# A change to a kernel

A Trainium2 kernel in raw Bass for eight cores. Each change is traced through the code before it is run; then its result is given, and at the end why.

## The inputs

From the reference program:

~~~python
kernel_name = 'mk_xattn_seq_d2_seqx_r8_94ce6d'
~~~

The reference program's inputs, by name, type and shape, before any split over the cores:

~~~text
x: float32 [4, 256, 256]
ctx_2048: float32 [4, 256, 256]
mask_BxS2_bf1: bool [4, 256]
L0_xattn_Wq: float32 [256, 256]
L0_xattn_Wk: float32 [256, 256]
L0_xattn_Wv: float32 [256, 256]
L0_xattn_Wo: float32 [256, 256]
L0_xattn_ln_gamma: float32 [256]
L0_xattn_ln_beta: float32 [256]
L0_xattn_gate: float32 [1]
L1_xattn_ln1_scale: float32 [256]
L1_xattn_ln1_offset: float32 [256]
L1_xattn_wq1: float32 [256, 2048]
L1_xattn_bq1: float32 [2048]
L1_xattn_wk1: float32 [256, 2048]
L1_xattn_bk1: float32 [2048]
L1_xattn_wv1: float32 [256, 2048]
L1_xattn_bv1: float32 [2048]
L1_xattn_wo1: float32 [2048, 256]
L1_xattn_bo1: float32 [256]
L1_xattn_bias_k1: float32 [1, 1, 16, 128]
L1_xattn_bias_v1: float32 [1, 1, 16, 128]
L1_xattn_ln2_scale: float32 [256]
L1_xattn_ln2_offset: float32 [256]
L1_xattn_wq2: float32 [256, 2048]
L1_xattn_bq2: float32 [2048]
L1_xattn_wk2: float32 [256, 2048]
L1_xattn_bk2: float32 [2048]
L1_xattn_wv2: float32 [256, 2048]
L1_xattn_bv2: float32 [2048]
L1_xattn_wo2: float32 [2048, 256]
L1_xattn_bo2: float32 [256]
L1_xattn_bias_k2: float32 [1, 1, 16, 128]
L1_xattn_bias_v2: float32 [1, 1, 16, 128]
L1_xattn_ln_mlp_scale: float32 [256]
L1_xattn_ln_mlp_offset: float32 [256]
L1_xattn_w_fc1: float32 [256, 1024]
L1_xattn_b_fc1: float32 [1024]
L1_xattn_w_fc2: float32 [1024, 256]
L1_xattn_b_fc2: float32 [256]
~~~

## The kernel

This version passes the check below. Parts that the changes do not touch are left out, as marked.

~~~python
from contextlib import ExitStack
import numpy as np
import concourse.bass as bass
from concourse import mybir
from concourse.alu_op_type import AluOpType as ALU
ACT = mybir.ActivationFunctionType
F32 = mybir.dt.float32
F32R = mybir.dt.float32r
U8 = mybir.dt.uint8
AX_X = mybir.AxisListType.X
P = 128
CORES = 8
BATCH, SEQ, HID = 4, 256, 256
QH = BATCH * SEQ // CORES // P
assert QH == 1
KT = HID // P
TT = SEQ // P
HEADS = 16
EPS = 1e-5
HD0 = HID // HEADS
SLOT0 = 32
HT0 = P // HD0
G0_PAIR = SLOT0 // HD0
HG0 = P // SLOT0
NG0 = HEADS // HG0
SCALE0 = float(HD0) ** -0.5
LAYERS = 2
HD = 128
SCALE = float(HD) ** -0.5
QUAD = 4
QW = QUAD * HD
QUADS = LAYERS * HEADS // QUAD
LQ = HEADS // QUAD
PAIRS = LAYERS * HEADS // 2
LP = HEADS // 2
TOK = SEQ + 1
KW = SEQ + 2
FF = 1024
FT = FF // P
WARM_UP = 10
VSLOTS = 4
PT_SLOTS = 4
WSLOTS = 2
COPIES = 8
W2_AT, W2_PARTS = 10, 4
C_LN = 0
NORMS = 4
C_GATE = C_LN + NORMS * 2 * KT
C_B1 = C_GATE + 1
C_OWN = C_B1 + FT
C_FIRST = C_OWN + G0_PAIR
C_BQ = C_FIRST
C_BK = C_BQ + LAYERS * HEADS
C_BIASK = C_BK + LAYERS * HEADS
C_BIASV = C_BIASK + LAYERS * HEADS
C_END = C_BIASV + LAYERS * HEADS
G0 = HEADS // 2
V, K, Q, A = "V", "K", "Q", "A"
GATED_FILL = {1: [(K, 0)], 2: [(K, 1)], 3: [(V, 0, 0)], 4: [(V, 0, 1)], 5: [(V, 1, 0)], 6: [(V, 1, 1)], 7: [(K, 2)],
              8: [(K, 3)], 9: [(V, 2, 0)]}
END_FILL = [
    {"transposes": [], "values": [(V, 2, 1)], "output": [(V, 3, 0), (V, 3, 1)], "norm": [(K, 4)], "queries": [(K, 5)]},
    {"transposes": [(K, 10)], "values": [(V, 5, 1)], "output": [(V, 6, 0), (K, 11)], "norm": [(K, 12)],
     "queries": [(K, 13)]},
]
STEP_FILL = {
    0: [(K, 6)], 1: [(K, 7)], 2: [(K, 8)], 3: [], 4: [(K, 9)], 5: [(V, 4, 0)], 6: [(V, 4, 1)], 7: [(V, 5, 0)],
    8: [(V, 6, 1)], 9: [], 10: [], 11: [], 12: [(K, 14)], 13: [(K, 15)], 14: [(V, 7, 0)], 15: [(V, 7, 1)],
}
BETA_AT = {2: -6, 3: -5, 4: 0, 5: 1, 6: 7, 7: 9}
GATED_AT = -(G0 + 3)
ACT_HI = {-12: [(K, 0, 0), (K, 0, 1)], -10: [(V, 0, 0), (V, 0, 1)], -9: [(V, 1, 0)], -8: [(V, 1, 1)],
          -7: [(K, 1, 0), (K, 1, 1)], -6: [(V, 2, 0), (V, 2, 1)], -5: [(K, 2, 0), (K, 2, 1)],
          -4: [(V, 3, 0)], -3: [(V, 3, 1)], -1: [(K, 3, 0), (K, 3, 1)],
          0: [(K, 4, 0), (K, 4, 1)], 1: [(V, 4, 0)], 2: [(V, 4, 1)], 3: [(V, 5, 0), (V, 5, 1)],
          4: [(K, 5, 0), (K, 5, 1)], 5: [(K, 6, 0), (K, 6, 1)], 6: [(V, 6, 0), (V, 6, 1)],
          8: [(K, 7, 0)], 9: [(K, 7, 1)], 10: [(V, 7, 0)], 11: [(V, 7, 1)]}
POOL_LO = {-12: [(K, 0, 0)], -10: [(V, 0, 0), (V, 0, 1)], -9: [(V, 1, 0)],
           -8: [(V, 1, 1)], -7: [(K, 1, 0), (K, 1, 1)], -6: [(V, 2, 0), (V, 2, 1)],
           -5: [(K, 2, 0), (K, 2, 1)], -4: [(V, 3, 0)], -3: [(V, 3, 1)], -1: [(K, 3, 0), (K, 3, 1)],
           0: [(K, 4, 0), (K, 4, 1)], 1: [(V, 4, 0)], 2: [(V, 4, 1)], 3: [(V, 5, 0), (V, 5, 1)],
           4: [(K, 5, 0), (K, 5, 1)], 5: [(K, 6, 0), (K, 6, 1)], 6: [(V, 6, 0), (V, 6, 1)],
           8: [(K, 7, 0)], 9: [(K, 7, 1)], 10: [(V, 7, 0)], 11: [(V, 7, 1)]}
def projection_order():
    order = ["Q0", "LN0", "K0"]
    for k in range(G0 + 2):
        order += GATED_FILL.get(k, [])
    for l in range(LAYERS):
        first, end = l * LP, END_FILL[l]
        order += end["transposes"] + end["values"] + end["output"] + end["norm"]
        order += [(Q, first)] + end["queries"] + [(Q, first + 1)]
        for p in range(first, first + LP):
            order += STEP_FILL[p]
            if p + 2 < first + LP:
                order.append((Q, p + 2))
    order += [(A, PAIRS - 1)] + [("F", i) for i in range(FT // 2)]
    return order
RING = projection_order()
RING_AT = {item: i for i, item in enumerate(RING)}
RING_BANKS = 3
def build_program(nc, x_rows, x_t, ctx_rows, ctx_t, mask_rows, cols, ident_in, w0q, w0k, w0v, w0o,
                  wv, wk, wq, wo, bv_rows, out_rows, w1, w2, out):
    with ExitStack() as ctx:
        def sb(name, shape, dt=F32, on=ctx):
            return on.enter_context(nc.sbuf_tensor(name, shape, dt))
        def sem(name):
            return ctx.enter_context(nc.semaphore(name))
        sc = ctx.enter_context(nc.psum_tensor("sc", [P, 2, 512], F32))
        pt_ps = ctx.enter_context(nc.psum_tensor("pt_ps", [P, 512], F32))
        a_ps = ctx.enter_context(nc.psum_tensor("a_ps", [P, 512], F32))
        o_ps = ctx.enter_context(nc.psum_tensor("o_ps", [P, 512], F32))
        ring = [ctx.enter_context(nc.psum_tensor(f"ring{i}", [P, 512], F32)) for i in range(RING_BANKS)]
        def ring_bank(item):
            return ring[RING_AT[item] % RING_BANKS]
        prm = sb("prm", [P, C_END])
        ident = sb("ident", [P, P])
        x = sb("x", [P, HID])
        xb = sb("xb", [P, HID])
        xn = sb("xn", [P, HID])
        zero, eps = sb("zero", [P, P]), sb("eps", [P, 1])
        hT = sb("hT", [P, KT, P])
        rows_b = sb("rows_b", [P, LAYERS + 1, HID])
        ln_st, ln_mv = sb("ln_st", [P, TT, 6]), sb("ln_mv", [P, TT, 2])
        ln_sd, ln_rstd = sb("ln_sd", [P, TT]), sb("ln_rstd", [P, TT])
        ctxH, ctxL = sb("ctxH", [P, KT, SEQ], F32R), sb("ctxL", [P, KT, SEQ], F32R)
        unread = sb("unread", [P, 2 * NORMS])
        told = sb("told", [P, 2])
        nb, sm, rs = sb("nb", [P, 2, 2]), sb("sm", [P, 2, 2]), sb("rs", [P, 2, 2])
        pr = sb("pr", [P, 2, 2, KW])
        pt = sb("pt", [P, PT_SLOTS, 512])
        wv_raw, wk_raw, wq_raw = [sb(n, [P, 2, KT * QW]) for n in ("wv_raw", "wk_raw", "wq_raw")]
        wo_raw = sb("wo_raw", [P, 2, QUAD * HID])
        wvH, wvL = sb("wvH", [P, WSLOTS, KT, QW], F32R), sb("wvL", [P, WSLOTS, KT, QW], F32R)
        wkH, wkL = sb("wkH", [P, WSLOTS, KT, QW], F32R), sb("wkL", [P, WSLOTS, KT, QW], F32R)
        woH, woL = sb("woH", [P, 2, QUAD, HID], F32R), sb("woL", [P, 2, QUAD, HID], F32R)
        bv_s, beta_s = sb("bv_s", [QUADS, 2, QW]), sb("beta_s", [QUADS, QW])
        beta = sb("beta", [P, 2, QW])
        beta_rows = nc.dram_tensor("beta_rows", (QUADS, COPIES, QW), F32).ap()
        kb_d = sb("kb_d", [P, LAYERS * HEADS])
        kb_s = sb("kb_s", [P, LAYERS * HEADS])
        kbH, kbL = sb("kbH", [P, LAYERS * HEADS], F32R), sb("kbL", [P, LAYERS * HEADS], F32R)
        qH, qL = sb("qH", [P, 2, 2, P], F32R), sb("qL", [P, 2, 2, P], F32R)
        kH, kL = sb("kH", [P, VSLOTS, QUAD, KW], F32R), sb("kL", [P, VSLOTS, QUAD, KW], F32R)
        v = sb("v", [P, VSLOTS, TT, QW])
        a_last = sb("a_last", [P, 2, P])
        aH, aL = sb("aH", [P, 2, 2, P], F32R), sb("aL", [P, 2, 2, P], F32R)
        gated = ctx.enter_context(ExitStack())
        rows_in = gated.enter_context(ExitStack())
        c_rows, c_n = sb("c_rows", [P, TT, HID], F32, rows_in), sb("c_n", [P, TT, HID], F32, rows_in)
        rows_in.close()
        s0 = sb("s0", [P, 2, 2, SEQ], F32, gated)
        xt = sb("xt", [P, KT, P], F32, gated)
        anT = sb("anT", [P, KT, SEQ], F32, gated)
        w0q_s, w0k_s, w0v_s = [sb(n, [P, KT, HID], F32, gated) for n in ("w0q_s", "w0k_s", "w0v_s")]
        w0o_s = sb("w0o_s", [P, NG0, HID], F32, gated)
        q0mH, q0mL = [sb(n, [P, G0_PAIR, KT * P], F32R, gated) for n in ("q0mH", "q0mL")]
        k0H, k0L = [sb(n, [P, KT, SEQ], F32R, gated) for n in ("k0H", "k0L")]
        v0p = sb("v0p", [P, TT, HEADS, SLOT0], F32, gated)
        mask8, maskb = sb("mask8", [P, SEQ], U8, gated), sb("maskb", [P, SEQ], F32, gated)
        a0 = sb("a0", [P, NG0, P], F32, gated)
        gated.close()
        w1_s = sb("w1_s", [P, KT, FF])
        w2_s, w2H, w2L = sb("w2_s", [P, FT, HID]), sb("w2H", [P, FT, HID], F32R), sb("w2L", [P, FT, HID], F32R)
        gel = wq_raw[:, 0].rearrange("p (f q) -> p f q", q=P)
        gelH, gelL = [t[:, 0].rearrange("p k (f q) -> p (k f) q", q=P) for t in (wvH, wvL)]
        res = sb("res", [P, HID])
        d_w0q, d_first, d_prm, d_w0k, d_w0v, d_w0o = [
            sem("d_" + n) for n in ("w0q", "first", "prm", "w0k", "w0v", "w0o")]
        d_crows = [sem(f"d_crows{t}") for t in range(TT)]
        c_dev, c_rs = sem("c_dev"), sem("c_rs")
        d_mask, d_x, d_rows, d_w1, d_w2, d_out = [
            sem("d_" + n) for n in ("mask", "x", "rows", "w1", "w2", "out")]
        ident_in_place, c_tr, x_tr, x_cp = [sem(n) for n in ("ident_in_place", "c_tr", "x_tr", "x_cp")]
        d_wv, d_wk, d_wq, d_beta = [[sem(f"d_{n}{i}") for i in range(2)] for n in ("wv", "wk", "wq", "beta")]
        d_bv, d_rows_out, d_wk_first = sem("d_bv"), sem("d_rows_out"), sem("d_wk_first")
        d_wo = [[sem(f"d_wo{i}{h}") for h in range(2)] for i in range(2)]
        c_hi, c_lo = sem("c_hi"), sem("c_lo")
        wv_hi, wv_lo, wk_hi, wk_lo = [
            [sem(f"{n}{i}") for i in range(WSLOTS)] for n in ("wv_hi", "wv_lo", "wk_hi", "wk_lo")]
        wo_hi, wo_lo = sem("wo_hi"), sem("wo_lo")
        beta_done, kb_diff, kb_scaled, kb_hi, kb_lo, kb_in = [
            sem(n) for n in ("beta_done", "kb_diff", "kb_scaled", "kb_hi", "kb_lo", "kb_in")]
        ln_stat, ln_agg, ln_dev, ln_rs, ln_xn, ln_tr, ln_aff = [
            sem(n) for n in ("ln_stat", "ln_agg", "ln_dev", "ln_rs", "ln_xn", "ln_tr", "ln_aff")]
        consts, last_aff = sem("consts"), sem("last_aff")
        q0_mm, q0m_hi, q0m_lo, k0_mm, k0_hi, k0_lo, v0_mm, v0_zero, v0_cp = [
            sem(n) for n in ("q0_mm", "q0m_hi", "q0m_lo", "k0_mm", "k0_hi", "k0_lo",
                             "v0_mm", "v0_zero", "v0_cp")]
        mask_s, mask_ready, gate_t, a0_cp, o0_mm = [
            sem(n) for n in ("mask_s", "mask_ready", "gate_t", "a0_cp", "o0_mm")]
        s_mm, s_max, s_exp, s_rs, s_norm, t_mm, pt_cp, pv_mm = [
            sem(n) for n in ("s_mm", "s_max", "s_exp", "s_rs", "s_norm", "t_mm", "pt_cp", "pv_mm")]
        a_hi, a_lo, o_mm, x_add, xb_add = [sem(n) for n in ("a_hi", "a_lo", "o_mm", "x_add", "xb_add")]
        q_mm, q_hi, q_lo, k_mm, k_hi, k_lo, v_mm, v_add = [
            sem(n) for n in ("q_mm", "q_hi", "q_lo", "k_mm", "k_hi", "k_lo", "v_mm", "v_add")]
        f1_mm, f1_gelu, w2_hi, w2_lo, gel_hi, gel_lo, f2_mm, f2_add = [
            sem(n) for n in ("f1_mm", "f1_gelu", "w2_hi", "w2_lo", "gel_hi", "gel_lo", "f2_mm", "f2_add")]
        as_f32 = lambda ap: ap.bitcast(F32)
        def w2_part(tile, i):
            f = FT // W2_PARTS
            return tile[:, i * f:(i + 1) * f, :]
        def context_bank(kt):
            return (ring_bank("LN0"), pt_ps)[kt]
        def gated_head(k, h):
            return k // 2 * HG0 + k % 2 + 2 * h
        def three_passes(pe, dst, lhs, rhs, first, last):
            pe.matmul(dst, lhs[0], rhs[0], start=first, stop=False)
            pe.matmul(dst, lhs[0], rhs[1], start=False, stop=False)
            return pe.matmul(dst, lhs[1], rhs[0], start=False, stop=last)
        def released(item):
            if item == "Q0":
                return q0m_lo, G0_PAIR
            if item == "LN0":
                return ln_aff, KT
            if item == "K0":
                return k0_lo, KT
            if item[0] == A:
                return a_hi, 2 * PAIRS
            if item[0] == "F":
                return f1_gelu, 2 * item[1] + 2
            if item[0] == V:
                return v_add, item[1] * TT + item[2] + 1
            return (k_lo, item[1] + 1) if item[0] == K else (q_lo, 2 * item[1] + 2)
        def split_count(n, halves):
            return n // WSLOTS * 2 + halves
        def heads_bank(p, h):
            hh = h if p == PAIRS - 1 else p % 2 * 2 + h
            return (ring_bank((A, p)) if p == PAIRS - 1 else a_ps)[:, hh * P:(hh + 1) * P]
        def half(ap, h):
            return ap[:, h * 512:(h + 1) * 512]
        def flat(ap):
            return ap.rearrange("p a b -> p (a b)")
        block = ctx.enter_context(nc.Block())
        @block.sync
        def _(sp):
            def load_wv(n):
                if n >= 2:
                    sp.wait_ge(wv_hi[(n - 2) % WSLOTS], split_count(n - 2, 2))
                    sp.wait_ge(wv_lo[(n - 2) % WSLOTS], split_count(n - 2, 2))
                sp.dma_start(wv_raw[:, n % 2, :], wv[n]).then_inc(d_wv[n % 2], 16)
            def load_wk(n):
                if n >= 2:
                    sp.wait_ge(wk_hi[(n - 2) % WSLOTS], split_count(n - 2, 2))
                    sp.wait_ge(wk_lo[(n - 2) % WSLOTS], split_count(n - 2, 2))
                sp.dma_start(wk_raw[:, n % 2, :], wk[n]).then_inc(d_wk[n % 2], 16)
            def load_beta(n):
                if n >= 2:
                    sp.wait_ge(v_add, TT * (n - 2) + TT)
                if n == 0:
                    sp.wait_ge(d_rows_out, 16)
                src = beta_rows[n]
                spread = bass.AP(tensor=src.tensor, offset=src.offset, ap=[[QW, COPIES], [0, P // COPIES], [1, QW]])
                sp.dma_start(beta[:, n % 2, :], spread).then_inc(d_beta[n % 2], 16)
            def load_wq(n):
                if n >= 2:
                    sp.wait_ge(q_mm, 2 * (n - 2) + 2)
                sp.dma_start(wq_raw[:, n % 2, :], wq[n]).then_inc(d_wq[n % 2], 16)
            def load_wo(n, h):
                if n >= 2:
                    sp.wait_ge(wo_hi, 2 * (n - 2) + h + 1)
                    sp.wait_ge(wo_lo, 2 * (n - 2) + h + 1)
                sp.dma_start(half(wo_raw[:, n % 2], h), half(wo[n], h)).then_inc(d_wo[n % 2][h], 16)
            def load_rows():
                sp.dma_start(flat(rows_b[:, :, :]), bass.AP(tensor=out_rows.tensor, offset=out_rows.offset,
                                                            ap=[[0, P], [1, (LAYERS + 1) * HID]])).then_inc(d_rows, 16)
            def load_w1():
                sp.wait_ge(x_add, 1)
                sp.dma_start(flat(w1_s[:, :, :]), w1).then_inc(d_w1, 16)
            def load_w2():
                sp.wait_ge(x_add, 1)
                sp.dma_start(flat(w2_s[:, :, :]), w2).then_inc(d_w2, 16)
            for t in range(TT):
                sp.dma_start(c_rows[:, t, :], ctx_rows[:, t * HID:(t + 1) * HID]).then_inc(d_crows[t], 16)
            sp.dma_start(x[:, :], x_rows).then_inc(d_x, 16)
            sp.dma_start(flat(w0q_s[:, :, :]), w0q).then_inc(d_w0q, 16)
            sp.dma_start(prm[:, 0:C_FIRST], cols[:, 0:C_FIRST]).then_inc(d_first, 16)
            sp.dma_start(flat(w0k_s[:, :, :]), w0k).then_inc(d_w0k, 16)
            sp.dma_start(prm[:, C_FIRST:C_END], cols[:, C_FIRST:C_END]).then_inc(d_prm, 16)
            sp.dma_start(mask8[:, :], mask_rows).then_inc(d_mask, 16)
            sp.dma_start(flat(w0v_s[:, :, :]), w0v).then_inc(d_w0v, 16)
            sp.dma_start(half(wk_raw[:, 0, :], 0), half(wk[0], 0)).then_inc(d_wk_first, 16)
            sp.dma_start(half(wk_raw[:, 0, :], 1), half(wk[0], 1)).then_inc(d_wk[0], 16)
            sp.wait_ge(beta_done, 1)
            sp.dma_start(beta_rows, beta_s[:, :].unsqueeze(1).to_broadcast([QUADS, COPIES, QW])).then_inc(d_rows_out, 16)
            load_wv(0)
            load_wv(1)
            load_beta(0)
            load_wk(1)
            sp.dma_start(flat(w0o_s[:, :, :]), w0o).then_inc(d_w0o, 16)
            load_beta(1)
            done_at = {item[:2]: step for step in sorted(POOL_LO) for item in POOL_LO[step]}
            later = [(max(2 * (n - 2) + h, n + h - 2), load_wo, n, h) for n in range(1, QUADS) for h in range(2)]
            for n in range(2, QUADS):
                later += [(done_at[V, n - 2], load_wv, n), (BETA_AT[n], load_beta, n),
                          (done_at[K, n - 2], load_wk, n), (2 * (n - 2) - 1, load_wq, n)]
            later += [(-8, load_wq, 0), (-6, load_wq, 1), (-5, load_wo, 0, 0), (-5, load_wo, 0, 1)]
            later += [(5, load_w2), (7, load_w1), (-4.5, load_rows)]
            for step, load, *quad in sorted(later, key=lambda entry: entry[0]):
                load(*quad)
            sp.wait_ge(f2_add, 1)
            sp.dma_start(out, res[:, :]).then_inc(d_out, 16)
            sp.wait_ge(d_out, 16)
        @block.tensor
        def _(pe):
            def take_bank(item):
                i = RING_AT[item]
                if i >= RING_BANKS:
                    pe.wait_ge(*released(RING[i - RING_BANKS]))
                return ring_bank(item)
            def norm_transposes(i):
                pe.wait_ge(ln_xn, TT + i)
                for kt in range(KT):
                    mm = pe.transpose(pt_ps[:, kt * P:(kt + 1) * P], xn[:, kt * P:(kt + 1) * P], ident[:, :])
                mm.then_inc(ln_tr, 1)
            def last_transposes():
                for kt in range(KT):
                    pe.wait_ge(ln_xn, TT + NORMS - 1 + kt)
                    pe.transpose((pt_ps, a_ps)[kt][:, 0:P], xn[:, kt * P:(kt + 1) * P], ident[:, :]).then_inc(ln_tr, 1)
            def project_v(n, tt):
                dst = take_bank((V, n, tt))
                pe.wait_ge(wv_lo[n % WSLOTS], split_count(n, 2))
                for kt in range(KT):
                    t = slice(tt * P, (tt + 1) * P)
                    w = n % WSLOTS
                    mm = three_passes(pe, dst[:, :], (ctxH[:, kt, t], ctxL[:, kt, t]),
                                      (wvH[:, w, kt, :], wvL[:, w, kt, :]), kt == 0, kt == KT - 1)
                mm.then_inc(v_mm, 1)
            def project_k(p):
                dst = take_bank((K, p))
                n = p // 2
                pe.wait_ge(wk_lo[n % WSLOTS], split_count(n, 2))
                for h in range(2):
                    for kt in range(KT):
                        c = (p % 2 * 2 + h) * HD
                        mm = three_passes(pe, dst[:, h * SEQ:(h + 1) * SEQ],
                                          (wkH[:, n % WSLOTS, kt, c:c + HD], wkL[:, n % WSLOTS, kt, c:c + HD]),
                                          (ctxH[:, kt, :], ctxL[:, kt, :]), kt == 0, kt == KT - 1)
                mm.then_inc(k_mm, 1)
            def project_q(p):
                dst = take_bank((Q, p))
                n = p // 2
                pe.wait_ge(d_wq[n % 2], 16 * (n // 2 + 1))
                pe.wait_ge(ln_aff, KT * (p // LP + 2))
                for h in range(2):
                    for kt in range(KT):
                        c = kt * QW + (p % 2 * 2 + h) * HD
                        mm = pe.matmul(dst[:, h * P:(h + 1) * P], wq_raw[:, n % 2, c:c + HD], hT[:, kt, :],
                                       start=kt == 0, stop=kt == KT - 1)
                mm.then_inc(q_mm, 1)
            def fill(items):
                for item in items:
                    if item[0] == V:
                        project_v(*item[1:])
                    else:
                        project_k(*item[1:])
            def keep_warm(products):
                for _ in range(products):
                    pe.matmul(sc[:, 0, 0:P], zero[:, :], zero[:, :], start=True, stop=True)
            pe.wait_ge(consts, 1)
            keep_warm(WARM_UP - 3)
            pe.wait_ge(ident_in_place, 1)
            for tt in range(TT):
                pe.wait_ge(d_crows[tt], 16)
                for kt in range(KT):
                    c = kt * SEQ + tt * P
                    mm = pe.transpose(o_ps[:, c:c + P], c_rows[:, tt, kt * P:(kt + 1) * P], ident[:, :])
            mm.then_inc(c_tr, 1)
            keep_warm(3)
            pe.wait_ge(d_x, 16)
            for kt in range(KT):
                mm = pe.transpose(sc[:, 1, kt * P:(kt + 1) * P], x[:, kt * P:(kt + 1) * P], ident[:, :])
            mm.then_inc(x_tr, 1)
            keep_warm(2)
            for tt in range(TT):
                pe.wait_ge(ln_xn, tt + 1)
                for kt in range(KT):
                    mm = pe.transpose(context_bank(kt)[:, tt * P:(tt + 1) * P], c_n[:, tt, kt * P:(kt + 1) * P],
                                      ident[:, :])
            mm.then_inc(ln_tr, 1)
            keep_warm(1)
            pe.wait_ge(x_cp, 1)
            pe.wait_ge(d_w0q, 16)
            for t in range(KT):
                for kt in range(KT):
                    mm = pe.matmul(ring_bank("Q0")[:, t * P:(t + 1) * P], w0q_s[:, kt, t * P:(t + 1) * P],
                                   xt[:, kt, :], start=kt == 0, stop=kt == KT - 1)
            mm.then_inc(q0_mm, 1)
            def gated_keys(t):
                if t == 0:
                    keep_warm(1)
                    pe.wait_ge(d_w0k, 16)
                    pe.wait_ge(ln_aff, KT)
                else:
                    pe.wait_ge(k0_lo, t)
                for kt in range(KT):
                    mm = pe.matmul(ring_bank("K0")[:, t * SEQ:(t + 1) * SEQ], w0k_s[:, kt, t * P:(t + 1) * P],
                                   anT[:, kt, :], start=kt == 0, stop=kt == KT - 1)
                mm.then_inc(k0_mm, 1)
            def gated_rows(tt):
                pe.wait_ge(d_w0v, 16)
                for kt in range(KT):
                    mm = pe.matmul(a_ps[:, tt * HID:(tt + 1) * HID], anT[:, kt, tt * P:(tt + 1) * P],
                                   w0v_s[:, kt, :], start=kt == 0, stop=kt == KT - 1)
                if tt == TT - 1:
                    mm.then_inc(v0_mm, 1)
            def transposes(s):
                pe.wait_ge(s_norm, s + 1)
                if s >= 1:
                    pe.wait_ge(pt_cp, s)
                for h in range(2):
                    for tt in range(TT):
                        c = (h * TT + tt) * P
                        mm = pe.transpose(pt_ps[:, c:c + P], pr[:, s % 2, h, tt * P:(tt + 1) * P], ident[:, :])
                mm.then_inc(t_mm, 1)
            def gated_scores(k):
# ... lines 416 to 421 left out
                passes = (q0mH, k0H), (q0mH, k0L), (q0mL, k0H)
                for i, (q0, k0) in enumerate(passes):
                    for h in range(2):
                        r = gated_head(k, h) % HT0 // G0_PAIR * SLOT0
# ... lines 426 to 442 left out
            def gated_output(g):
                if g == 0:
                    pe.wait_ge(d_w0o, 16)
                    pe.wait_ge(c_lo, 1)
                pe.wait_ge(a0_cp, g + 1)
                mm = pe.matmul(o_ps[:, 0:HID], a0[:, g, :], w0o_s[:, g, :], start=g == 0, stop=g == NG0 - 1)
                if g == NG0 - 1:
                    mm.then_inc(o0_mm, 1)
# ... lines 451 to 554 left out
            output(p - 3)
            pe.wait_ge(xb_add, LAYERS)
            pe.matmul(o_ps[:, 0:HID], ident[:, :], xb[:, :], start=False, stop=False)
            transposes(G0 + p)
            values(p - 1)
            output(p - 2)
            values(p)
            output(p - 1)
            output(p)
            keep_warm(9)
            last_transposes()
            keep_warm(1)
            pe.wait_ge(d_w1, 16)
            first_two = [(0, 0), (2, 0), (0, 1), (2, 1)]
            for f, kt in first_two + [(f, kt) for f in (1, 3, 4, 5, 6, 7) for kt in range(KT)]:
                i, j = f // 2, f % 2
                if j == 0 and kt == 0:
                    take_bank(("F", i))
                if f == 0:
                    if kt == 0:
                        pe.wait_ge(ln_aff, KT * (NORMS - 1) + 1)
                    else:
                        pe.wait_ge(last_aff, 1)
                mm = pe.matmul(ring_bank(("F", i))[:, j * P:(j + 1) * P], w1_s[:, kt, f * P:(f + 1) * P], hT[:, kt, :],
                               start=kt == 0, stop=kt == KT - 1)
                if j == 1 and kt == KT - 1:
                    mm.then_inc(f1_mm, 1)
            pe.wait_ge(w2_lo, W2_PARTS)
            pe.wait_ge(xb_add, LAYERS + 1)
            for f in range(FT):
                pe.wait_ge(gel_lo, f // 2 + 1)
                mm = three_passes(pe, o_ps[:, 0:HID], (gelH[:, f, :], gelL[:, f, :]), (w2H[:, f, :], w2L[:, f, :]),
                                  f == 0, f == FT - 1)
            mm.then_inc(f2_mm, 1)
        @block.scalar
        def _(act):
            def norm_affine(i, kt, dst, src):
                act.wait_ge(ln_tr, i + 1)
                c = C_LN + i * 2 * KT + kt
                act.activation(dst, src, ACT.Identity, bias=prm[:, c + KT:c + KT + 1],
                               scale=prm[:, c:c + 1]).then_inc(ln_aff, 1)
            def gated_keys_hi(t):
                act.wait_ge(k0_mm, t + 1)
                act.activation(k0H[:, t, :], ring_bank("K0")[:, t * SEQ:(t + 1) * SEQ], ACT.Copy).then_inc(k0_hi, 1)
            def load_table(func, i):
                act.activation(unread[:, i:i + 1], eps[:, :], func)
            def norm_deviation(i):
                act.wait_ge(ln_agg, TT + i)
                act.activation(ln_sd[:, 0:1], ln_mv[:, 0:1, 1], ACT.Sqrt,
                               bias=eps[:, :]).then_inc(ln_dev, 1)
            def splits_hi(step):
                for kind, n, h in ACT_HI.get(step, []):
                    raw, hi, loaded, done, used = {
                        V: (wv_raw, wvH, d_wv, wv_hi, v_mm), K: (wk_raw, wkH, d_wk, wk_hi, k_mm)}[kind]
                    if (kind, n, h) == (K, 0, 0):
                        act.wait_ge(d_wk_first, 16)
                    else:
                        act.wait_ge(loaded[n % 2], 16 * (n // 2 + 1))
                    if n >= WSLOTS:
                        act.wait_ge(used, 2 * (n - WSLOTS) + 2)
                    act.activation(half(flat(hi[:, n % WSLOTS]), h), half(raw[:, n % 2, :], h),
                                   ACT.Copy).then_inc(done[n % WSLOTS], 1)
            def exponentials(s, src, scale, width):
                act.wait_ge(s_max, s + 1)
                if s >= 2:
                    act.wait_ge(t_mm, s - 1)
                    act.wait_ge(s_rs, s - 1)
                for h in range(2):
                    e = act.activation(pr[:, s % 2, h, 0:width], src[:, h, 0:width], ACT.Exp,
                                       bias=nb[:, s % 2, h:h + 1], scale=scale, accum_out=sm[:, s % 2, h:h + 1])
                e.then_inc(s_exp, 1)
            def copy_transposed(s):
                act.wait_ge(t_mm, s + 1)
                if s >= PT_SLOTS:
                    act.wait_ge(pv_mm, s - PT_SLOTS + 1)
                act.activation(pt[:, s % PT_SLOTS, :], pt_ps[:, :], ACT.Copy).then_inc(pt_cp, 1)
            def key_hi(p):
                act.wait_ge(k_mm, p + 1)
                n = p // 2
                if n >= VSLOTS:
                    act.wait_ge(s_mm, G0 + 2 * (n - VSLOTS) + 2)
                act.activation(kH[:, n % VSLOTS, p % 2 * 2:p % 2 * 2 + 2, 0:SEQ],
                               ring_bank((K, p))[:, :].rearrange("p (h t) -> p h t", h=2),
                               ACT.Copy, scale=SCALE).then_inc(k_hi, 1)
            def query_hi(p):
                act.wait_ge(q_mm, p + 1)
                if p >= 2:
                    act.wait_ge(s_mm, G0 + p - 1)
                for h in range(2):
                    c = C_BQ + 2 * p + h
                    act.activation(qH[:, p % 2, h, :], ring_bank((Q, p))[:, h * P:(h + 1) * P], ACT.Identity,
                                   bias=prm[:, c:c + 1]).then_inc(q_hi, 1)
            def values_hi(p):
                act.wait_ge(pv_mm, G0 + p + 1)
                if p >= 2:
                    act.wait_ge(o_mm, p - 1)
                for h in range(2):
                    c = C_BIASV + 2 * p + h
                    dst = aH[:, p % 2, h, :] if p < PAIRS - 1 else a_last[:, h, :]
                    act.activation(dst, heads_bank(p, h), ACT.Identity, bias=prm[:, c:c + 1]).then_inc(a_hi, 1)
            def fill_hi(items):
                for item in items:
                    if item[0] == K:
                        key_hi(item[1])
            act.dma_start(flat(bv_s[:, :, :]), bv_rows).then_inc(d_bv, 16)
            act.wait_ge(consts, 2)
            load_table(ACT.Sqrt, 0)
            for t in range(TT):
                act.wait_ge(ln_agg, t + 1)
                act.activation(ln_sd[:, t:t + 1], ln_mv[:, t, 1:2], ACT.Sqrt,
                               bias=eps[:, :]).then_inc(ln_dev if t == TT - 1 else c_dev, 1)
            load_table(ACT.Exp, 1)
            act.wait_ge(d_first, 16)
            norm_affine(0, 0, anT[:, 0, :], context_bank(0)[:, 0:SEQ])
            act.wait_ge(c_tr, 1)
            act.activation(flat(ctxH[:, :, :]), o_ps[:, :], ACT.Copy).then_inc(c_hi, 1)
            act.activation(prm[:, C_GATE:C_GATE + 1], prm[:, C_GATE:C_GATE + 1], ACT.Tanh).then_inc(gate_t, 1)
            act.wait_ge(q0_mm, 1)
            for i in range(G0_PAIR):
                act.activation(q0mH[:, i, :], ring_bank("Q0")[:, 0:KT * P], ACT.Copy,
                               scale=prm[:, C_OWN + i:C_OWN + i + 1]).then_inc(q0m_hi, 1)
            gated_keys_hi(0)
            act.wait_ge(kb_scaled, 1)
            act.activation(kbH[:, :], kb_s[:, :], ACT.Copy).then_inc(kb_hi, 1)
            splits_hi(GATED_AT - 1)
            for k in range(G0 + 3):
                if k >= 4 and k % 2 == 0:
                    g = (k - 4) // 2
                    act.wait_ge(pv_mm, k - 2)
                    act.activation(a0[:, g, :], a_ps[:, g * P:(g + 1) * P], ACT.Copy).then_inc(a0_cp, 1)
                if 2 <= k < G0 + 2:
                    copy_transposed(k - 2)
                if k == 1:
                    gated_keys_hi(1)
                fill_hi(GATED_FILL.get(k - 1, []))
                splits_hi(GATED_AT + k)
                if k < G0:
                    exponentials(k, s0[:, k % 2], -1.0, SEQ)
            for l in range(LAYERS):
                first, last = l * LP, (l + 1) * LP - 1
                load_table(ACT.Sqrt, 2 * l + 2)
                norm_deviation(l + 1)
                load_table(ACT.Exp, 2 * l + 3)
                fill_hi(END_FILL[l]["output"])
                for kt in range(KT):
                    norm_affine(l + 1, kt, hT[:, kt, :], pt_ps[:, kt * P:(kt + 1) * P])
                fill_hi(END_FILL[l]["norm"])
                query_hi(first)
                fill_hi(END_FILL[l]["queries"])
                query_hi(first + 1)
                for p in range(first, min(last + 2, PAIRS - 2)):
                    if p > first:
                        copy_transposed(G0 + p - 1)
                    if p <= last:
                        exponentials(G0 + p, sc, 1.0, TOK)
                    fill_hi(STEP_FILL[p] if p <= last else END_FILL[l + 1]["transposes"])
                    if p + 2 <= last:
                        query_hi(p + 2)
                    if first < p:
                        values_hi(p - 1)
                    if p <= last:
                        splits_hi(p)
                    if p == last + 1:
                        fill_hi(END_FILL[l + 1]["values"])
            p = PAIRS - 1
            copy_transposed(G0 + p - 2)
            exponentials(G0 + p - 1, sc, 1.0, TOK)
            values_hi(p - 2)
            copy_transposed(G0 + p - 1)
            exponentials(G0 + p, sc, 1.0, TOK)
            copy_transposed(G0 + p)
            values_hi(p - 1)
            values_hi(p)
            load_table(ACT.Sqrt, 2 * NORMS - 2)
            norm_deviation(NORMS - 1)
            norm_affine(NORMS - 1, 0, hT[:, 0, :], pt_ps[:, 0:P])
            load_table(ACT.Gelu, 2 * NORMS - 1)
            for f in range(FT):
                act.wait_ge(f1_mm, f // 2 + 1)
                act.activation(gel[:, f, :], ring_bank(("F", f // 2))[:, f % 2 * P:(f % 2 + 1) * P], ACT.Gelu,
                               bias=prm[:, C_B1 + f:C_B1 + f + 1]).then_inc(f1_gelu, 1)
        @block.vector
        def _(dve):
            def norm(i, srcs, dsts, done, parts=1):
                for t, src in enumerate(srcs):
                    dve.bn_stats(ln_st[:, t, :], src).then_inc(ln_stat, 1)
                dve.wait_ge(ln_stat, done + len(srcs))
                for t in range(len(srcs)):
                    dve.bn_aggr(ln_mv[:, t, :], ln_st[:, t, :]).then_inc(ln_agg, 1)
                t = len(srcs)
                dve.wait_ge(ln_dev, i + 1)
                dve.reciprocal(ln_rstd[:, 0:t], ln_sd[:, 0:t]).then_inc(ln_rs, 1)
                dve.wait_ge(ln_rs, i + 1)
                w = HID // parts
                for t, (src, dst) in enumerate(zip(srcs, dsts)):
                    for c in range(parts):
                        dve.tensor_scalar(dst[:, c * w:(c + 1) * w], src[:, c * w:(c + 1) * w], ln_mv[:, t, 0:1],
                                          ln_rstd[:, t:t + 1], ALU.subtract, ALU.mult).then_inc(ln_xn, 1)
            def maxima(p):
                s = G0 + p
                dve.wait_ge(s_mm, s + 1)
                dve.wait_ge(s_exp, s - 1)
                dve.tensor_reduce(nb[:, s % 2, :], sc[:, :, 0:TOK], AX_X, ALU.max, negate=True).then_inc(s_max, 1)
            def normalise(s):
                dve.wait_ge(s_exp, s + 1)
                dve.reciprocal(rs[:, s % 2, :], sm[:, s % 2, :]).then_inc(s_rs, 1)
                dve.wait_ge(s_rs, s + 1)
                for h in range(2):
                    t = dve.tensor_scalar(pr[:, s % 2, h, 0:SEQ], pr[:, s % 2, h, 0:SEQ],
                                          rs[:, s % 2, h:h + 1], None, ALU.mult, ALU.add, accum_out=told[:, h:h + 1])
                t.then_inc(s_norm, 1)
            def value_add(n, tt):
                dve.wait_ge(v_mm, TT * n + tt + 1)
                dve.wait_ge(d_beta[n % 2], 16 * (n // 2 + 1))
                if n >= VSLOTS:
                    dve.wait_ge(pv_mm, G0 + 2 * (n - VSLOTS) + 2)
                dve.tensor_tensor(v[:, n % VSLOTS, tt, :], ring_bank((V, n, tt))[:, :], beta[:, n % 2, :],
                                  ALU.add).then_inc(v_add, 1)
            def key_lo(p):
                n = p // 2
                dve.wait_ge(k_hi, p + 1)
                hh = p % 2 * 2
                dve.scalar_tensor_tensor(kL[:, n % VSLOTS, hh:hh + 2, 0:SEQ],
                                         ring_bank((K, p))[:, :].rearrange("p (h t) -> p h t", h=2), SCALE,
                                         as_f32(kH[:, n % VSLOTS, hh:hh + 2, 0:SEQ]),
                                         ALU.mult, ALU.subtract).then_inc(k_lo, 1)
            def query_lo(p):
                dve.wait_ge(q_hi, 2 * p + 2)
                for h in range(2):
                    c = C_BQ + 2 * p + h
                    dve.scalar_tensor_tensor(qL[:, p % 2, h, :], ring_bank((Q, p))[:, h * P:(h + 1) * P],
                                             prm[:, c:c + 1], as_f32(qH[:, p % 2, h, :]),
                                             ALU.add, ALU.subtract).then_inc(q_lo, 1)
            def values_lo(p):
                dve.wait_ge(a_hi, 2 * p + 2)
                for h in range(2):
                    c, hh = C_BIASV + 2 * p + h, p % 2 * 2 + h
                    dve.scalar_tensor_tensor(aL[:, p % 2, h, :], a_ps[:, hh * P:(hh + 1) * P], prm[:, c:c + 1],
                                             as_f32(aH[:, p % 2, h, :]), ALU.add, ALU.subtract).then_inc(a_lo, 1)
            def split_wo_hi(n, h):
                dve.wait_ge(d_wo[n % 2][h], 16 * (n // 2 + 1))
                if n >= 2:
                    dve.wait_ge(o_mm, 2 * (n - 2) + 2)
                dve.tensor_copy(half(flat(woH[:, n % 2]), h), half(wo_raw[:, n % 2], h)).then_inc(wo_hi, 1)
            def fill_lo(items):
                for item in items:
                    if item[0] == V:
                        value_add(*item[1:])
                    else:
                        key_lo(item[1])
            def mask_queries():
                src = ring_bank("Q0")[:, 0:KT * P]
                dve.wait_ge(q0m_hi, G0_PAIR)
                for i in range(G0_PAIR):
                    dve.scalar_tensor_tensor(q0mL[:, i, :], src, prm[:, C_OWN + i:C_OWN + i + 1],
                                             as_f32(q0mH[:, i, :]), ALU.mult, ALU.subtract).then_inc(q0m_lo, 1)
            def gated_keys_lo(t):
                dve.wait_ge(k0_hi, t + 1)
                dve.tensor_tensor(k0L[:, t, :], ring_bank("K0")[:, t * SEQ:(t + 1) * SEQ], as_f32(k0H[:, t, :]),
                                  ALU.subtract).then_inc(k0_lo, 1)
            def gated_values_copy():
                dve.wait_ge(v0_zero, 1)
                dve.wait_ge(v0_mm, 1)
                dve.tensor_copy(v0p[:, :, :, 0:HD0].rearrange("p t h d -> p (t h) d"),
                                a_ps[:, :].rearrange("p (n d) -> p n d", d=HD0)).then_inc(v0_cp, 1)
            def gated_maxima(k):
                dve.wait_ge(s_mm, k + 1)
                if k >= 2:
                    dve.wait_ge(s_exp, k - 1)
                for h in range(2):
                    t = dve.tensor_tensor_reduce(
                        out=s0[:, k % 2, h, :], in0=sc[:, h, 0:SEQ], in1=maskb[:, :],
                        scale=-1.0, scalar=3.0e38, op0=ALU.add, op1=ALU.min, accum_out=nb[:, k % 2, h:h + 1])
                t.then_inc(s_max, 1)
# ... lines 829 to 842 left out
            dve.wait_ge(x_tr, 1)
            dve.tensor_copy(flat(xt[:, :, :]), sc[:, 1, 0:KT * P]).then_inc(x_cp, 1)
            dve.wait_ge(d_first, 16)
            dve.wait_ge(ln_tr, 1)
            dve.tensor_scalar(anT[:, 1, :], context_bank(1)[:, 0:SEQ], prm[:, C_LN + 1:C_LN + 2],
                              prm[:, C_LN + KT + 1:C_LN + KT + 2], ALU.mult, ALU.add).then_inc(ln_aff, 1)
            dve.wait_ge(c_hi, 1)
            dve.tensor_tensor(flat(ctxL[:, :, :]), o_ps[:, :], as_f32(flat(ctxH[:, :, :])),
                              ALU.subtract).then_inc(c_lo, 1)
            dve.wait_ge(d_mask, 16)
# ... lines 853 to 861 left out
            dve.wait_ge(wk_hi[0], 2)
            dve.tensor_tensor(half(flat(wkL[:, 0]), 1), half(wk_raw[:, 0, :], 1), as_f32(half(flat(wkH[:, 0]), 1)),
                              ALU.subtract).then_inc(wk_lo[0], 1)
            gated_maxima(1)
# ... lines 866 to 941 left out
        def _(pool):
            def key_bias(n):
                if n >= VSLOTS:
                    pool.wait_ge(s_mm, G0 + 2 * (n - VSLOTS) + 2)
                for dst, src in ((kH, kbH), (kL, kbL)):
                    t = pool.tensor_scalar(dst[:, n % VSLOTS, :, SEQ:KW],
                                           as_f32(src[:, n * QUAD:(n + 1) * QUAD]).unsqueeze(2).to_broadcast(
                                               [P, QUAD, KW - SEQ]), 1.0, 1.0, ALU.mult, ALU.mult)
                t.then_inc(kb_in, 1)
            def splits_lo(step):
                for kind, n, h in POOL_LO.get(step, []):
                    raw, hi, lo, ready, done = {
                        V: (wv_raw, wvH, wvL, wv_hi, wv_lo), K: (wk_raw, wkH, wkL, wk_hi, wk_lo)}[kind]
                    pool.wait_ge(ready[n % WSLOTS], split_count(n, h + 1))
                    pool.tensor_tensor(half(flat(lo[:, n % WSLOTS]), h), half(raw[:, n % 2, :], h),
                                       as_f32(half(flat(hi[:, n % WSLOTS]), h)),
                                       ALU.subtract).then_inc(done[n % WSLOTS], 1)
            def split_wo_lo(n, h):
                pool.wait_ge(wo_hi, 2 * n + h + 1)
                if n >= 2:
                    pool.wait_ge(o_mm, 2 * (n - 2) + 2)
                pool.tensor_tensor(half(flat(woL[:, n % 2]), h), half(wo_raw[:, n % 2], h),
                                   as_f32(half(flat(woH[:, n % 2]), h)), ALU.subtract).then_inc(wo_lo, 1)
            pool.wait_ge(consts, 1)
            pool.affine_select(ident[:, :], zero[:, :], [[-1, P]], ALU.not_equal, 1.0, base=0,
                               channel_multiplier=1).then_inc(ident_in_place, 1)
            pool.memset(v0p[:, :, :, :], 0.0).then_inc(v0_zero, 1)
            pool.wait_ge(d_bv, 16)
            pool.tensor_tensor(beta_s[:, :], bv_s[:, 0, :], bv_s[:, 1, :], ALU.subtract).then_inc(beta_done, 1)
            pool.wait_ge(d_prm, 16)
            pool.tensor_tensor(kb_d[:, :], prm[:, C_BIASK:C_BIASK + LAYERS * HEADS],
# ... lines 973 to 1000 left out
def _by_partition(a):
    n = a.shape[0] // P
    return a.reshape(n, P, a.shape[1]).transpose(1, 0, 2).reshape(P, -1)
def _layout(i):
# ... lines 1005 to 1013 left out
    own = np.arange(P)[:, None] // HD0 % G0_PAIR == np.arange(G0_PAIR)[None, :]
# ... lines 1015 to 1021 left out
    def quads(name):
        w = np.stack(layer(name)).reshape(LAYERS, KT, P, LQ, QW)
        return w.transpose(0, 3, 2, 1, 4).reshape(QUADS, P, KT * QW)
    wo = np.stack(layer("wo")).reshape(LAYERS, LQ, QUAD, HD, HID).transpose(0, 1, 3, 2, 4).reshape(QUADS, P, -1)
    bv_rows = np.stack([np.stack(layer("bv")).reshape(QUADS, QW), np.stack(layer("bias_v")).reshape(QUADS, QW)], 1)
    shared = {
        "cols": cols, "ident_in": np.eye(P, dtype=np.float32),
        "w0q": _by_partition(f["L0_xattn_Wq"].T), "w0k": _by_partition(f["L0_xattn_Wk"].T),
        "w0v": _by_partition(f["L0_xattn_Wv"].T), "w0o": w0o.reshape(P, -1),
        "wv": quads("wv"), "wk": quads("wk"), "wq": quads("wq"), "wo": wo,
        "bv_rows": bv_rows.reshape(QUADS, 2 * QW),
        "out_rows": np.concatenate(layer("bo") + [f[pre + "b_fc2"]]).reshape(1, -1),
        "w1": _by_partition(f[pre + "w_fc1"]), "w2": _by_partition(f[pre + "w_fc2"]),
    }
    maps = []
    for c in range(CORES):
        b, q = c // (CORES // BATCH), c % (CORES // BATCH)
        rows = f["x"][b, q * P:(q + 1) * P]
        mask = f["mask_BxS2_bf1"][b:b + 1].view(np.uint8)
        maps.append({"x_rows": rows, "x_t": _by_partition(rows.T), "ctx_rows": _by_partition(f["ctx_2048"][b]),
                     "ctx_t": _by_partition(f["ctx_2048"][b].T), "mask_rows": np.broadcast_to(mask, (P, SEQ)),
                     **shared})
    return [{k: np.ascontiguousarray(v) for k, v in m.items()} for m in maps]
def kernel(**inputs):
    import concourse.bacc as bacc
    from concourse.bass_utils import run_bass_kernel_spmd
    nc = bacc.Bacc("TRN2", target_bir_lowering=False, num_devices=CORES)
    maps = _layout(inputs)
    args = {name: nc.dram_tensor(name, a.shape, mybir.dt.from_np(a.dtype), kind="ExternalInput").ap()
            for name, a in maps[0].items()}
    out = nc.dram_tensor("out", (P, HID), F32, kind="ExternalOutput").ap()
    build_program(nc, **args, out=out)
    r = run_bass_kernel_spmd(nc, maps, core_ids=list(range(CORES)))
    return np.stack([r.results[c]["out"] for c in range(CORES)]).reshape(BATCH, SEQ, HID)
~~~

## The check

Each version is built for the chip and then run in the instruction-level simulator with its race detector on. The run must end, and the outputs must be finite and agree with the reference within bounds. A version can fail by a data race, a semaphore race, a deadlock, NaN or inf, wrong values, a read of memory that it has not written, or a refusal by the build. The simulator fills memory that was never written with NaN and refuses most reads of bytes that still belong to an earlier tile.

## Change 1, to the kernel above

~~~diff
--- before.py
+++ after.py
@@ -43,6 +43,7 @@
 WSLOTS = 2
 COPIES = 8
 W2_AT, W2_PARTS = 10, 4
+TOUCHED = 16
 C_LN = 0
 NORMS = 4
 C_GATE = C_LN + NORMS * 2 * KT
@@ -125,6 +126,7 @@
         ctxH, ctxL = sb("ctxH", [P, KT, SEQ], F32R), sb("ctxL", [P, KT, SEQ], F32R)
         unread = sb("unread", [P, 2 * NORMS])
         told = sb("told", [P, 2])
+        touch = sb("touch", [TOUCHED, 3, 8])
         nb, sm, rs = sb("nb", [P, 2, 2]), sb("sm", [P, 2, 2]), sb("rs", [P, 2, 2])
         pr = sb("pr", [P, 2, 2, KW])
         pt = sb("pt", [P, PT_SLOTS, 512])
@@ -172,7 +174,7 @@
             sem("d_" + n) for n in ("mask", "x", "rows", "w1", "w2", "out")]
         ident_in_place, c_tr, x_tr, x_cp = [sem(n) for n in ("ident_in_place", "c_tr", "x_tr", "x_cp")]
         d_wv, d_wk, d_wq, d_beta = [[sem(f"d_{n}{i}") for i in range(2)] for n in ("wv", "wk", "wq", "beta")]
-        d_bv, d_rows_out, d_wk_first = sem("d_bv"), sem("d_rows_out"), sem("d_wk_first")
+        d_bv, d_rows_out, d_wk_first, d_touch = sem("d_bv"), sem("d_rows_out"), sem("d_wk_first"), sem("d_touch")
         d_wo = [[sem(f"d_wo{i}{h}") for h in range(2)] for i in range(2)]
         c_hi, c_lo = sem("c_hi"), sem("c_lo")
         wv_hi, wv_lo, wk_hi, wk_lo = [
@@ -656,9 +658,11 @@
                 for item in items:
                     if item[0] == K:
                         key_hi(item[1])
-            act.dma_start(flat(bv_s[:, :, :]), bv_rows).then_inc(d_bv, 16)
+            for i, src in enumerate((x_rows, w0q, w0k)):
+                act.dma_start(touch[:, i, :], src[0:P:P // TOUCHED, 0:8]).then_inc(d_touch, 16)
             act.wait_ge(consts, 2)
             load_table(ACT.Sqrt, 0)
+            act.dma_start(flat(bv_s[:, :, :]), bv_rows).then_inc(d_bv, 16)
             for t in range(TT):
                 act.wait_ge(ln_agg, t + 1)
                 act.activation(ln_sd[:, t:t + 1], ln_mv[:, t, 1:2], ACT.Sqrt,
~~~

### Trace

1. The hunks in order.
   - Constant `TOUCHED = 16`.
   - SBUF tensor `touch`, shape [16, 3, 8] in F32, 96 bytes per partition.
   - Semaphore `d_touch`, added beside `d_wk_first`.
   - On the scalar queue, the `bv_s` load moves from before `act.wait_ge(consts, 2)` to after `load_table(ACT.Sqrt, 0)`. In its old place stand three DMAs from `x_rows`, `w0q` and `w0k` into `touch[:, i, :]`, each incrementing `d_touch` by 16.

2. Shapes. `src[0:P:P // TOUCHED, 0:8]` is `0:128:8`, which gives 16 rows: 0, 8, ..., 120. `x_rows` is [128, 256]. `w0q` and `w0k` come from `_by_partition` of a 256x256 array: n = 2, so [128, 512]. All three are DRAM APs with at least 8 columns. The source is [16, 8]. The destination `touch[:, i, :]` is [16, 8] with partition step one row, and its free run is 8 elements at offset 8i. The shapes match.

3. Legality of the DMA. The source strides rows in DRAM, where a step of 8 rows is allowed; the last dimension is contiguous, 32 bytes. The SBUF side takes its partitions from dim 0 alone. Both sides are F32, so no cast is asked of a queue that cannot cast. Small runs are slow but legal by the Trainium skill's DMA page. An increment of 16 satisfies the rule for DMA semaphores.

4. Do the three writes overlap? i = 0 covers elements 0..7, i = 1 covers 8..15, i = 2 covers 16..23 of each partition's 24. They are disjoint. No printed line reads `touch`. The DRAM sources are ExternalInput tensors that are only read: `sp.dma_start(x[:, :], x_rows)` and the `w0q`, `w0k` loads read the same bytes, and read against read is no conflict.

5. Does `touch` alias another tensor? It is entered on `ctx`, before `gated` opens, and `ctx` lives until the end of `build_program`. The reuse regions are `rows_in.close()` and `gated.close()`, whose bytes are taken again by later tensors; `touch` lies below both. It shifts all later tensors by the same amount, so the overlays `c_rows`/`s0` and gated/`w1_s` keep their relative layout, apart from possible padding.

6. Could the shift push SBUF over its limit? Counted per partition in KiB, with the gated part overlaid. Before `gated`: `prm` about 0.6; `ident`, `zero` 1; `x`, `xb`, `xn` 3; `hT` 1; `rows_b` 3; `ctxH`, `ctxL` 4; `pr` 4.03; `pt` 8; the three raw pairs 24; `wo_raw` 8; `wvH`..`wkL` 32; `woH`, `woL` 16; `bv_s`, `beta_s` 6; `beta` 4; `kb_*` 0.5; `qH`, `qL` 4; `kH`, `kL` 32.25; `v` 16; `a_last` 1; `aH`, `aL` 4. The sum is near 172.7.
   Gated: `s0` 4, `xt` 1, `anT` 2, three weights 6, `w0o_s` 4, `q0m` 4, `k0` 4, `v0p` 4, masks 1.25, `a0` 2, giving 32.25. After gated: `w1_s` 8, `w2_*` 24, `res` 1, giving 33. The total is near 205.8 against about 208.

7. That is within 5 KiB, so bytes are needed. Small items: `prm` has C_END = 16+1+8+2+128 = 155 columns, 620; `eps` 4; `ln_*` 48+16+8+8 = 80; `unread` 32; `told` 8; `nb`, `sm`, `rs` 48; `pr` 4·258·4 = 4128; `kb_*` 4·128 = 512; `kH`, `kL` 2·4·4·258·4 = 33024. These total 38456. Large items: 1024+3072+1024+3072+4096+8192+24576+8192+32768+16384+6144+4096+4096+16384+1024+4096 = 138240. With 33792 for the tail the sum is 210488. Adding 96 gives 210584, against about 212,800. About 2.2 KB remain, and rounding each of some fifty tensors to 32 bytes would add less than 1 KB.

8. Does moving the `bv_s` load close a cycle? It now follows `consts >= 2`. The Pool stream first waits `consts` 1, then `d_bv` 16; the lines that increment `consts` are left out. In the printed Pool stream nothing before `pool.wait_ge(d_bv, 16)` increments it, and `pool.wait_ge(consts, 1)` shows that another engine supplies the first count. The second must serve `eps` for `load_table`, which ran before any DVE norm. ACT previously had to pass this same wait before `ln_dev`, `c_dev` and everything else. A cycle would need the second increment to depend on `d_bv`, `beta_done` or `kb_*`. `eps` is a constant, needed before the first norm, so such a dependence is unlikely, though the lines are not printed.

9. `bv_s` itself: it is written once, by the DMA, and read by Pool after `d_bv`. Later in place, it still has the same single increment and wait. `sp.wait_ge(beta_done, 1)` precedes only `load_wv(0)` and later loads. Before the `bv_s` load ACT needs nothing of those, so no loop closes.

10. `d_touch` reaches 48 with three DMAs in flight on one semaphore. The Trainium skill's DMA page warns that intermediate values are then ambiguous, but nothing waits on it. Semaphores: one more is added to roughly 110 to 120, under the 256 on the core, of which some are reserved. Does an unawaited DMA at kernel end matter? It writes a private buffer and has no reader.

11. Weighing: no certain fault. The riskiest new access is the unawaited `touch` writes, closed by disjoint slices in a tensor that lives throughout; next is the delayed `bv_s`, closed by `pool.wait_ge(d_bv, 16)`. The forecast is a pass.

Verdict before the run: it passes the check (chance of passing: 92 in 100).

### Result

The version failed with a semaphore race.

~~~text
SemaphoreRace: The program ends on core 0 but no engine of the core is ordered after these semaphore increments. Wait for each on core 0 before the program ends (a plain Pool drain also waits for Pool's own DMAs):
  semaphore $131 d_touch: Activation (I-1435) (incremented it to 16), Activation (I-1436) (incremented it to 32), Activation (I-1437) (incremented it to 48)
~~~

## Trying a fix

The message names three increments of `d_touch`, by Activation instructions I-1435, I-1436 and I-1437, to 16, 32 and 48. They come from the added loop over `x_rows`, `w0q` and `w0k`, whose DMAs each end in `.then_inc(d_touch, 16)`: 3 × 16 = 48. No line of the change waits on `d_touch`, so no engine is ordered after any of the three, and the program may end with them open. Step 10 saw the missing wait and judged it by readers of `touch` only. A repair can make one engine wait for the full 48; a smaller count would not prove that all three landed. The sync stream already ends on `sp.wait_ge(d_out, 16)`; a wait beside it leaves the scalar queue as the change set it. The moved `bv_s` load keeps its wait on `d_bv`.

~~~diff
--- before.py
+++ after.py
@@ -303,4 +303,5 @@
             sp.dma_start(out, res[:, :]).then_inc(d_out, 16)
             sp.wait_ge(d_out, 16)
+            sp.wait_ge(d_touch, 48)
         @block.tensor
         def _(pe):
~~~

The wait counts all three increments, so the sync engine is ordered after each before the program ends. It cannot deadlock: the three DMAs are issued first on the scalar queue, with no wait before them, and nothing follows the new wait on the sync queue. No tensor or semaphore is added. The run reached the end of the program before the report, which speaks against a deadlock from the later `bv_s` load. What remains is a second fault that this report hid, which is unlikely. Chance of passing: 95 in 100.

The patched version passed the check.

The run confirms that waiting for all 48 counts at the end of the sync stream satisfies the check; the patched version was not run on a chip. The patch cures the fault by ordering one engine after the three loads, and every part of the change stays. It gives up only the freedom to end before they land. The same wait could stand at the end of the scalar stream. That the moved `bv_s` load closes no cycle is now also shown.

## Why change 1 failed

The rule that decides the case is the one in the checker's report: before the program ends, some engine of the core must be ordered after each DMA's semaphore increment, read buffer or not. The kernel before the change had no such loads. The later `bv_s` load does not stand in for them: it has 8 rows, so it runs on 8 engines, while each of the three has 16 rows and runs on 16, and the Trainium skill's DMA page says that completion is not FIFO per issuing engine: a later DMA on fewer engines says nothing about an earlier one's other engines.

On a chip the output would likely be right. That page wants a DMA semaphore at 0 on first use, so whether a late increment could disturb a later execution stays open.

The trace in hindsight. Step 10 went wrong. It asked whether an unawaited DMA at kernel end matters and answered with the data alone, taking an increment without a waiter to be harmless. Step 11 repeated it by naming disjoint slices as what closes the risk. The printed tail `.then_inc(d_out, 16)` followed by `sp.wait_ge(d_out, 16)` shows the program waiting for a DMA whose result no engine reads; the three new loads had no such wait until the patched version.

Two smaller faults. Step 10 puts the existing semaphores at roughly 110 to 120; the printed declarations give 105, so 106 with `d_touch`, and its conclusion that they stay under the 256 on the core, of which some are reserved, holds. Step 9 says that the wait on `beta_done` precedes only `load_wv(0)` and later loads; it also precedes the `beta_rows` store.

To carry over. When a change adds a DMA with `then_inc`, find what orders some engine of that core after its full increment before the program ends, even if no engine reads the buffer, such as a wait for the full count or, for Pool's own DMAs, a plain Pool drain; a private, unread destination does not satisfy this checker.
